# A change to a kernel

A Trainium2 kernel in raw Bass. Each change is traced through the code before it is run; then its result is given, and at the end why.

## The inputs

From the reference program:

~~~python
kernel_name = 'mk_prb_d4_jaxref_r8_0ba322'
~~~

The reference program's inputs, by name, type and shape:

~~~text
L0_attn_hidden_states: float32 [2, 512, 256]
L0_attn_Wq: float32 [256, 256]
L0_attn_bq: float32 [256]
L0_attn_Wk: float32 [256, 256]
L0_attn_bk: float32 [256]
L0_attn_Wv: float32 [256, 256]
L0_attn_bv: float32 [256]
L0_attn_Wo: float32 [256, 256]
L0_attn_bo: float32 [256]
L0_attn_truth_gate: float32 [1]
L0_attn_balance_gate: float32 [1]
L0_attn_order_gate: float32 [1]
L0_attn_justice_gate: float32 [1]
L0_attn_harmony_gate: float32 [1]
L0_ffn_w_gate: float32 [1024, 256]
L0_ffn_w_up: float32 [1024, 256]
L0_ffn_w_down: float32 [256, 1024]
L1_attn_Wq: float32 [256, 256]
L1_attn_Wk: float32 [256, 256]
L1_attn_Wv: float32 [256, 256]
L1_attn_Wo: float32 [256, 256]
L1_attn_Wg1: float32 [256, 16]
L1_attn_Wg2: float32 [16, 256]
L1_attn_norm_weight: float32 [256]
L1_ffn_gate_w: float32 [256, 8]
L1_ffn_w_gate: float32 [8, 256, 176]
L1_ffn_w_up: float32 [8, 256, 176]
L1_ffn_w_down: float32 [8, 176, 256]
L1_ffn_sw_gate: float32 [256, 352]
L1_ffn_sw_up: float32 [256, 352]
L1_ffn_sw_down: float32 [352, 256]
L2_attn_wq: float32 [256, 256]
L2_attn_wk: float32 [256, 64]
L2_attn_wv: float32 [256, 64]
L2_attn_wo: float32 [256, 256]
L2_ffn_router_weight: float32 [8, 256]
L2_ffn_router_bias: float32 [8]
L2_ffn_gate_up_proj: float32 [8, 256, 512]
L2_ffn_gate_up_proj_bias: float32 [8, 512]
L2_ffn_down_proj: float32 [8, 256, 256]
L2_ffn_down_proj_bias: float32 [8, 256]
L3_attn_memory: float32 [256, 128]
L3_attn_Wq: float32 [1024, 256]
L3_attn_Wk: float32 [1024, 128]
L3_attn_Wv: float32 [1024, 128]
L3_attn_Wo: float32 [256, 1024]
L3_attn_log_beta: float32 [8]
L3_attn_g_state: float32 [256]
L3_attn_b_state: float32 [256]
L3_attn_g_mem: float32 [128]
L3_attn_b_mem: float32 [128]
L3_ffn_gate_w: float32 [16, 256]
L3_ffn_expert_gate_up: float32 [16, 352, 256]
L3_ffn_expert_down: float32 [16, 256, 176]
L3_ffn_shared_gate_up: float32 [1408, 256]
L3_ffn_shared_down: float32 [256, 704]
L3_ffn_shared_gate_vec: float32 [1, 256]
~~~

## The kernel

This version passes the check below. Parts that the changes do not touch are left out, as marked.

~~~python
from contextlib import ExitStack
import concourse.bass as bass
from concourse import mybir
F32 = mybir.dt.float32
BF16 = mybir.dt.bfloat16
ALU = mybir.AluOpType
ACT = mybir.ActivationFunctionType
AX = mybir.AxisListType
P = 128
D = 256
KD = D // P
AREA = 17800
WAREA = 6144
B, S = 2, 512
TOK = B * S
NT = TOK // P
TPS = S // P
H, HD = 16, 16
GH = P // HD
NG = H // GH
VW = HD + 1
# ... lines 22 to 34 left out
def build(nc, a, out):
    with ExitStack() as ctx:
        def sb(name, shape, dt=F32):
            return ctx.enter_context(nc.sbuf_tensor(name, shape, dt))
# ... lines 39 to 42 left out
        def part(layer, shape, area=area, taken=taken, AREA=AREA):
            size = 1
            for k in shape[1:]:
                size *= k
            at = taken[layer]
            taken[layer] = at + size
            assert at + size <= AREA
            names = "abcd"[:len(shape) - 1]
            return area[:, at:at + size].rearrange(f"p ({' '.join(names)}) -> p {' '.join(names)}",
                                                   **dict(zip(names, shape[1:])))
        def wpart(layer, shape):
            return part(layer, shape, warea, wtaken, WAREA)
        def sem(name):
            return ctx.enter_context(nc.semaphore(name))
        bank = [ctx.enter_context(nc.psum_tensor(f"bank{i}", [P, 512], F32)) for i in range(8)]
        ident = sb("ident", [P, P])
        identb = sb("identb", [P, P], BF16)
        head_mask = sb("head_mask", [P, GH])
        causal = sb("causal", [P, P])
# ... lines 62 to 73 left out
        decay = wpart(0, [P, H, P])
        decay_q = sb("decay_q", [P, H])
        decay_k = sb("decay_k", [P, H])
        lam_chunk = sb("lam_chunk", [P, NG, P])
# ... lines 78 to 82 left out
        xnT = sb("xnT", [P, KD, TOK])
        xn = sb("xn", [P, 2, D])
        st6 = sb("st6", [P, NT, 6])
        mv = sb("mv", [P, NT, 2])
        rstd = sb("rstd", [P, NT])
# ... lines 88 to 99 stand in the diff
        probs = sb("probs", [P, NT, 16])
        comb = sb("comb", [P, NT, NE])
        combp = sb("combp", [P, NT, CR], BF16)
        combT = sb("combT", [CR, TOK], BF16)
# ... lines 104 to 116 left out
        phase_done = sem("phase_done")
        loaded = [sem(f"weights{n}_loaded") for n in range(4)]
        x_loaded = sem("x_loaded")
        phases = {}
        def barrier(eng):
            n = phases[eng.engine] = phases.get(eng.engine, 0) + 1
            eng.drain().then_inc(phase_done, 1)
            eng.wait_ge(phase_done, 4 * n)
        def mm(o, l, r, start=True, stop=True):
            return nc.tensor.matmul(o, l, r, start=start, stop=stop)
# ... lines 127 to 148 left out
        LS = {k: sem(k) for k in total(0)}
# ... lines 150 to 174 left out
        def scalar_norm(act, n):
            s, at = LS, AT[n]
            act.wait_ge(s["rstd_ready"], at["rstd_ready"] + 1)
            for t in range(NT):
                if t >= 2:
                    act.wait_ge(s["xn_T"], at["xn_T"] + t - 1)
                act.activation(xn[:, t % 2, :], x[:, t, :], ACT.Identity, bias=nmr[:, t:t + 1],
                               scale=rstd[:, t:t + 1]).then_inc(s["xn_ready"], 1)
        def tensor_norm(pe, n):
            s, at = LS, AT[n]
            for t in range(NT):
                pe.wait_ge(s["xn_ready"], at["xn_ready"] + t + 1)
                if t >= 2:
                    pe.wait_ge(s["xnT_ready"], at["xnT_ready"] + t - 1)
                for k in range(KD):
# ... lines 190 to 195 stand in the diff
            def turn(t):
                pe.wait_ge(s["qk_tok"], at["qk_tok"] + t + 1)
                if t >= 2:
                    pe.wait_ge(s["qk_copied"], at["qk_copied"] + t - 1)
                for c in range(4):
                    last = nc.tensor.transpose(bank[4 + t % 2][:, c * P:(c + 1) * P],
                                               tok[:, t % 2, c * P:(c + 1) * P], ident[:])
                last.then_inc(s["qk_T"], 1)
            for t in range(NT):
# ... lines 205 to 207 left out
                ts = slice(t * P, (t + 1) * P)
                for k in range(KD):
                    last = mm(bank[t % 2][:], xnT[:, k, ts], wqkv[n][:, k, 0:512], k == 0, k == KD - 1)
# ... lines 211 to 222 left out
        def vector_project(dve, n):
            s, at = LS, AT[n]
            for t in range(NT):
# ... lines 226 to 231 left out
                else:
                    src = qk[:]
                    if n == 1:
# ... lines 235 to 239 left out
                        src = tmp[:, 0, :]
                    sh = src.rearrange("p (h a e) -> p h a e", a=2, e=HD // 2)
                    oh = o.rearrange("p (h a e) -> p h a e", a=2, e=HD // 2)
                    mh = tmp[:, 1, :].rearrange("p (h a e) -> p h a e", a=2, e=HD // 2)
                    cs = [rope[:, n - 1, t % TPS, i, :].unsqueeze(1).to_broadcast([P, 2 * H, HD // 2]) for i in (0, 1)]
# ... lines 245 to 248 left out
                    dve.tensor_tensor(oh[:, :, 0, :], oh[:, :, 0, :], mh[:, :, 0, :], ALU.subtract)
                    dve.tensor_tensor(oh[:, :, 1, :], oh[:, :, 1, :], mh[:, :, 1, :], ALU.add)
                    dve.drain().then_inc(s["qk_tok"], 1)
                if n == 0:
# ... lines 253 to 259 stand in the diff
                                      tok[:, t % 2, D:].rearrange("p (h e) -> p h e", e=HD),
                                      decay_k[:].unsqueeze(2).to_broadcast([P, H, HD]), ALU.mult)
                dve.wait_ge(s["v_ready"], at["v_ready"] + t + 1)
                vb = bank[2 + t % 2]
# ... lines 264 to 287 stand in the diff
                    act.wait_ge(s["qk_ready"], at["qk_ready"] + t + 1)
                    if t >= 2:
                        act.wait_ge(s["qk_tok"], at["qk_tok"] + t - 1)
                    act.activation(th[:, t % 2, :], bank[t % 2][:], ACT.Tanh, scale=0.5).then_inc(silu_tanh, 1)
                    if t:
                        out_T(t - 1)
                else:
                    out_T(t)
# ... lines 296 to 302 stand in the diff
            s, at = LS, AT[n]
            for t in range(NT):
                if t >= 2:
                    pe.wait_ge(s["aoT_ready"], at["aoT_ready"] + t - 1)
                for k in range(KD):
                    last = nc.tensor.transpose(bank[t % 2][:, k * P:(k + 1) * P], ao[:, t, k * P:(k + 1) * P], ident[:])
# ... lines 309 to 312 left out
        def tensor_out_product(pe, n, t):
# ... lines 314 to 317 left out
            for k in range(KD):
                last = mm(bank[2 + t % 2][:, 0:D], aoT[:, k, t * P:(t + 1) * P], wo[n][:, k, :], k == 0, k == KD - 1)
            last.then_inc(s["o_ready"], 1)
        def scalar_out(act, n):
            s, at = LS, AT[n]
            for t in range(NT):
                act.wait_ge(s["ao_T"], at["ao_T"] + t + 1)
                act.activation(aoT[:, :, t * P:(t + 1) * P], bank[t % 2][:, 0:D].rearrange("p (k t) -> p k t", k=KD),
                               ACT.Copy).then_inc(s["aoT_ready"], 1)
        def vector_out(dve, n):
            s, at = LS, AT[n]
            if n == 0:
                dve.tensor_tensor(x[:], x[:], bo[:].unsqueeze(1).to_broadcast([P, NT, D]), ALU.add)
                dve.drain()
# ... lines 332 to 500 stand in the diff
        kn_ready = sem("kn_ready")
        row_ready = sem("row_ready")
        fac_ready = sem("fac_ready")
        gate_exp = sem("gate_exp")
        gates_ready = sem("gates_ready")
        order_ready = sem("order_ready")
        order_pos = sb("order_pos", [P, TPS])
        gt = sb("gt", [P, 16])
        def scalar_gates(act):
            act.wait_ge(loaded[0], LOADS[0])
            act.activation(gt[:, 0:5], gates[:], ACT.Exp, scale=-1.0).then_inc(gate_exp, 1)
            act.wait_ge(gates_ready, 1)
            act.activation(order_exp[:], order_pos[:], ACT.Exp, scale=gt[:, 7:8]).then_inc(order_ready, 1)
        def vector_gates(dve):
            dve.wait_ge(gate_exp, 1)
            dve.tensor_scalar(gt[:, 0:5], gt[:, 0:5], 1.0, None, ALU.add)
            dve.drain()
            dve.reciprocal(gt[:, 5:10], gt[:, 0:5])
            dve.drain()
            dve.tensor_scalar(cpair[:, 0, 1:2], gt[:, 8:9], -0.1 * HD ** -0.5, HD ** -0.5, ALU.mult, ALU.add)
            dve.memset(cpair[:, 0, 0:1], HD ** -0.5)
            dve.memset(cpair[:, 1, :], HD ** -0.5)
            dve.memset(half_neg[:], -0.5)
            dve.memset(half_pos[:], 0.5)
            dve.memset(comb[:], 0.0)
            dve.tensor_copy(identb[:], ident[:])
# ... lines 527 to 551 stand in the diff
            dve.drain()
            dve.tensor_tensor(rowu[:], rowu[:], lnz[:], ALU.subtract)
            dve.drain()
            dve.tensor_scalar(rowu[:], rowu[:], gt[:, 6:7], -0.1 / LN_S, ALU.mult, ALU.mult)
            dve.wait_ge(kn_ready, 1)
            dve.tensor_scalar(rowt[:], knorm[:], gt[:, 5:6], -0.01, ALU.mult, ALU.mult)
# ... lines 558 to 572 stand in the diff
            dve.tensor_tensor(rowt[:], rowc[:], lnz[:], ALU.subtract)
            dve.drain()
# ... lines 575 to 590 stand in the diff
        stmp = part(1, [P, NG, P])
        g1T = part(1, [P, TOK])[0:HD, :]
        gsig = part(1, [P, 2, D])
        ms = sb("ms", [P, NT, H])
        L1 = {k: sem(f"lin_{k}") for k in ("g1_ready", "g1_copied", "qx_ready", "qx_used", "sc_ready", "sc_masked",
                                            "own_ready", "own_read", "st_ready", "st_done", "gate_ready", "gate_th",
                                            "gate_read", "ms_ready", "ms_root")}
        def tensor_linear(pe):
            s = L1
            for c in range(2):
                for k in range(KD):
                    last = mm(bank[c][0:HD, :], wg1[:, k, :], xnT[:, k, c * 512:(c + 1) * 512], k == 0, k == KD - 1)
                last.then_inc(s["g1_ready"], 1)
            pe.wait_ge(s["g1_copied"], 2)
            for t in range(NT):
                first = t % TPS == 0
                ts = slice(t * P, (t + 1) * P)
                if t:
                    pe.wait_ge(s["gate_read"], t)
                mm(bank[7][:, 0:D], g1T[:, ts], wg2[:]).then_inc(s["gate_ready"], 1)
                for g in range(NG):
                    pe.wait_ge(s["qx_ready"], t * NG + g + 1)
# ... lines 613 to 619 stand in the diff
                    pe.wait_ge(s["own_read"], t)
# ... lines 621 to 638 stand in the diff
            for c in range(2):
                act.wait_ge(s["g1_ready"], c + 1)
                act.activation(g1T[:, c * 512:(c + 1) * 512], bank[c][0:HD, :], ACT.Copy).then_inc(s["g1_copied"], 1)
            for t in range(NT):
# ... lines 643 to 645 left out
                act.activation(gsig[:, t % 2, :], bank[7][:, 0:D], ACT.Tanh, scale=0.5).then_inc(s["gate_read"], 1)
        def vector_linear(dve):
            s = L1
            for t in range(NT):
                first = t % TPS == 0
                ts = slice(t * P, (t + 1) * P)
# ... lines 652 to 658 stand in the diff
                    dve.wait_ge(s["own_ready"], t)
                for g in range(NG):
                    dve.wait_ge(s["sc_ready"], t * NG + g + 1)
                    for c in range(2):
                        h = g * GH + 4 * c
# ... lines 664 to 667 left out
                new = bank[6][:, 0:D].rearrange("p (g e) -> p g e", g=NG)
                dve.tensor_tensor(stmp[:], new, own_block[:].unsqueeze(1).to_broadcast([P, NG, P]), ALU.mult)
                if first:
                    dve.drain()
                    dve.tensor_copy(state[:], stmp[:]).then_inc(s["st_done"], 1)
                else:
                    dve.tensor_tensor(state[:], state[:], lam_chunk[:], ALU.mult)
                    dve.drain()
                    dve.tensor_tensor(state[:], state[:], stmp[:], ALU.add).then_inc(s["st_done"], 1)
# ... lines 677 to 810 left out
        def sync_ffn(sp, n, first, count):
            s, at = LS, AT[n]
            base = sum(CHUNKS[:n])
            with sp.Fori(first, first + count) as p:
                sp.wait_ge(s["guA_used"], at["guA_used"] + p + 1)
                sp.dma_start(wgu[0][:], a["gu"][bass.ds(p * 2 + base, 1), :, :].rearrange("a p n -> (a p) n")).then_inc(s["guA_loaded"], 16)
                if n:
                    sp.dma_start(sel[0][:], a[f"sel{n}"][bass.ds(p * 2, 1), :, :].rearrange("a p n -> (a p) n")).then_inc(s["guA_loaded"], 16)
                sp.wait_ge(s["guB_used"], at["guB_used"] + p + 1)
                sp.dma_start(wgu[1][:], a["gu"][bass.ds(p * 2 + base + 1, 1), :, :].rearrange("a p n -> (a p) n")).then_inc(s["guB_loaded"], 16)
                if n:
                    sp.dma_start(sel[1][:], a[f"sel{n}"][bass.ds(p * 2 + 1, 1), :, :].rearrange("a p n -> (a p) n")).then_inc(s["guB_loaded"], 16)
                sp.wait_ge(s["down_used"], at["down_used"] + p + 1)
                sp.dma_start(wd[:], a["down"][bass.ds(p * 2 + base, 2), :, :].rearrange("a p n -> p a n")).then_inc(s["down_loaded"], 16)
# ... lines 825 to 829 left out
        def tensor_ffn_pair(pe, n, p):
            s, at = LS, AT[n]
            inc = 32 if n else 16
            def gate_up(u):
# ... lines 834 to 836 left out
                ts = slice(half * 512, half * 512 + 512)
# ... lines 838 to 870 left out
        def scalar_ffn_pair(act, n, p):
            s, at = LS, AT[n]
            for u in range(4):
                if n == 2:
                    act.wait_ge(s["gate_clipped"], at["gate_clipped"] + p * 4 + u + 1)
                    act.activation(th[:, u % 2, :], gl[:, u % 2, :], ACT.Tanh, scale=0.5 * 1.702).then_inc(s["tanh_ready"], 1)
                else:
                    act.wait_ge(s["gate_ready"], at["gate_ready"] + p * 4 + u + 1)
                    act.wait_ge(s["gate_used"], at["gate_used"] + p * 4 + u + 1)
                    act.activation(th[:, u % 2, :], bank[GB][:], ACT.Tanh, scale=0.5).then_inc(s["tanh_ready"], 1)
# ... lines 881 to 885 left out
        def vector_ffn_pair(dve, n, p):
            s, at = LS, AT[n]
            def unit(u):
                i = u % 2
                h = hT[:, u, :]
                if n == 2:
                    bias = [gu_bias[:, bass.ds(p * 2 + u % 2, 1), c:c + 1] for c in (0, 1)]
# ... lines 893 to 933 left out
        bias2_ready = sem("bias2_ready")
        bias2_added = sem("bias2_added")
        def tensor_bias2(pe):
            for t in range(NT):
# ... lines 938 to 940 left out
                mm(bank[t % 2][:, 0:D], cf[:, (t % 4) * P:(t % 4 + 1) * P], dbias[:]).then_inc(bias2_ready, 1)
# ... lines 942 to 972 left out
        N3 = {k: sem(f"mem_{k}") for k in ("stats", "rstd", "normed", "turned", "copied", "kv_ready", "kv_copied",
# ... lines 974 to 976 left out
        def scalar_norm3(act):
# ... lines 978 to 986 left out
            for m in range(2):
                act.activation(mem[:, m, :], mem[:, m, :], ACT.Identity, bias=nm3[:, NT + m:NT + m + 1],
                               scale=rs3[:, NT + m:NT + m + 1]).then_inc(N3["normed"], 1)
        def vector_norm3(dve):
# ... lines 991 to 1002 left out
            for t in range(NT):
                dve.wait_ge(N3["turned"], t + 1)
# ... lines 1005 to 1008 left out
            dve.wait_ge(N3["turned"], NT + 1)
# ... lines 1010 to 1029 left out
        def tensor_norm3(pe):
            for t in range(NT):
# ... lines 1032 to 1036 left out
                last.then_inc(N3["turned"], 1)
# ... lines 1038 to 1040 left out
            last.then_inc(N3["turned"], 1)
            pe.wait_ge(N3["copied"], NT + 1)
            for h in range(H3):
                if h >= 2:
                    pe.wait_ge(N3["kv_copied"], h - 1)
                mm(bank[4 + h % 2][:, 0:MEM], wk3[:, h * HD3:(h + 1) * HD3], memT[:]).then_inc(N3["kv_ready"], 1)
# ... lines 1047 to 1053 left out
        head3_ready = sem("mem_head_ready")
        head3_used = sem("mem_head_used")
# ... lines 1056 to 1091 left out
        def scalar_attention3(act, h):
            n = N3
            def take_xi(i, j):
                act.wait_ge(n["q_ready"], h * 8 + j + 1)
                act.activation(xi[i][:], bank[2 * i][:], ACT.Copy).then_inc(n["xi_ready"], 1)
            for i in range(2):
                take_xi(i, i)
            for st in range(STEPS3):
                for it in range(NEWTON + 1):
                    for i in range(2):
                        j = st * 2 + i
                        act.wait_ge(n["tau_ready"], h * 6 * (NEWTON + 1) + st * 2 * (NEWTON + 1) + it * 2 + i + 1)
                        for t in range(TPS):
                            if it < NEWTON:
                                act.activation(re3[:, i, t, :], sc3[i][:, t, :], ACT.Relu, bias=tau[:, i, t:t + 1],
                                               accum_out=s1[:, i, t:t + 1])
# ... lines 1108 to 1185 left out
        out_stored = sem("out_stored")
# ... lines 1187 to 1191 left out
        def _(sp):
            sp.dma_start(x[:], a["x"]).then_inc(x_loaded, 16)
            for n in range(4):
                if n == 3:
                    sp.wait_ge(phase_done, 4 * 13)
                for dst, name in loads[n]:
                    src = a[name]
                    if load_broadcast(name):
                        src = src.to_broadcast([P] + list(src.shape[1:]))
                    sp.dma_start(dst[:], src).then_inc(loaded[n], 16)
# ... lines 1202 to 1209 left out
        def ffn_loop(eng, pair, n, first=0, count=None):
# ... lines 1211 to 1298 left out
        def _(dve):
# ... lines 1300 to 1342 left out
            with dve.Fori(0, H3) as h:
# ... lines 1344 to 1348 left out
        def _(pool):
            pool.wait_ge(gates_ready, 1)
            for n in range(3):
                pool_norm(pool, n)
                barrier(pool)
                barrier(pool)
                if n == 0:
# ... lines 1356 to 1361 stand in the diff
                if n != 1:
                    barrier(pool)
# ... lines 1364 to 1406 left out
        for part in range(3):
# ... lines 1408 to 1412 left out
def kernel(**inputs):
# ... lines 1414 to 1421 left out
    def row(*names):
# ... lines 1423 to 1450 left out
    gu, bias = i["L2_ffn_gate_up_proj"], i["L2_ffn_gate_up_proj_bias"]
# ... lines 1452 to 1460 left out
    first = 0
    for n, (g, u, d, b) in enumerate(ffn):
        hidden, width = g.shape[1], CHUNKS[n] * P
        for at, w in ((0, g), (2 * P, u)):
# ... lines 1465 to 1482 left out
~~~

## The check

Each version is built for the chip and then run in the instruction-level simulator with its race detector on. The run must end, and the outputs must be finite and agree with the reference within bounds. A version can fail by a data race, a semaphore race, a deadlock, NaN or inf, wrong values, a read of memory that it has not written, or a refusal by the build. The simulator fills memory that was never written with NaN and refuses most reads of bytes that still belong to an earlier tile.

## Change 1, to the kernel above

~~~diff
--- before.py
+++ after.py
@@ -88,12 +88,12 @@
         nmr = sb("nmr", [P, NT])
         tok = sb("tok", [P, 2, 512])
         tmp = sb("tmp", [P, 2, 512])
-        qT = part(0, [P, NG, TOK])
-        kT = part(0, [P, NG, TOK])
-        v = part(0, [P, NT, H, VW])
+        qT = part(0, [P, B * NG, S])
+        kT = part(0, [P, B * NG, S])
+        v = part(0, [P, B * H + 2, TPS, VW])
         taken[1] = taken[0]
-        kdT = part(0, [P, NG, TOK])
-        raw = part(0, [P, NT, H, VW])
+        kdT = part(0, [P, B * NG, S])
+        raw = part(0, [P, B * H + 2, TPS, VW])
         ao = sb("ao", [P, NT, D])
         aoT = sb("aoT", [P, KD, TOK])
         logits = sb("logits", [P, NT, 16])
@@ -190,6 +190,15 @@
                     last = nc.tensor.transpose(bank[t % 2][:, k * P:(k + 1) * P], xn[:, t % 2, k * P:(k + 1) * P],
                                                ident[:])
                 last.then_inc(s["xn_T"], 1)
+        def heads_of(t):
+            b = t // TPS
+            return slice(b * H, (b + 1) * H)
+        def v_of(t, first=0, count=H):
+            at = 2 + t // TPS * H + first
+            return v[:, at:at + count, t % TPS, :]
+        def group_of(t):
+            b, c = t // TPS, t % TPS
+            return (slice(None), slice(b * NG, (b + 1) * NG), slice(c * P, (c + 1) * P))
         def tensor_project(pe, n):
             s, at = LS, AT[n]
             vw = wqkv[n].shape[2] - 512
@@ -253,7 +262,7 @@
                     dve.drain()
                     dve.tensor_tensor(tmp[:, 0, 0:D], tok[:, t % 2, D:], tok[:, t % 2, D:], ALU.mult)
                     dve.drain()
-                    dve.tensor_reduce(knorm[:, t, :], tmp[:, 0, 0:D].rearrange("p (h e) -> p h e", e=HD), AX.X, ALU.add)
+                    dve.tensor_reduce(knorm[:, heads_of(t), t % TPS], tmp[:, 0, 0:D].rearrange("p (h e) -> p h e", e=HD), AX.X, ALU.add)
                 if n == 1:
                     dve.drain()
                     dve.tensor_tensor(kd[:, t, :].rearrange("p (h e) -> p h e", e=HD),
@@ -264,24 +273,26 @@
                 if n == 0:
                     dve.tensor_tensor(tmp[:, 1, 0:D], vb[:, 0:D], bqkv[:, 512:], ALU.add)
                     dve.drain().then_inc(s["v_copied"], 1)
-                    dve.tensor_scalar(v[:, t, :, 0:HD], tmp[:, 1, 0:D].rearrange("p (h e) -> p h e", e=HD),
+                    dve.tensor_scalar(v_of(t)[:, :, 0:HD], tmp[:, 1, 0:D].rearrange("p (h e) -> p h e", e=HD),
                                       order_exp[:, t % TPS:t % TPS + 1], None, ALU.mult)
-                    dve.tensor_copy(v[:, t, :, HD], order_exp[:, t % TPS:t % TPS + 1].to_broadcast([P, H]))
+                    dve.tensor_copy(v_of(t)[:, :, HD], order_exp[:, t % TPS:t % TPS + 1].to_broadcast([P, H]))
                 elif n == 1:
-                    dve.tensor_copy(v[:, t, :, 0:HD], vb[:, 0:D].rearrange("p (h e) -> p h e", e=HD))
+                    dve.tensor_copy(v_of(t)[:, :, 0:HD], vb[:, 0:D].rearrange("p (h e) -> p h e", e=HD))
                     dve.tensor_copy(logits[:, t, 0:8], vb[:, D:D + 8]).then_inc(s["v_copied"], 1)
                 else:
-                    dve.tensor_copy(v[:, t, 0:4, 0:HD], vb[:, 0:64].rearrange("p (h e) -> p h e", e=HD))
+                    for r in range(4):
+                        dve.tensor_copy(v_of(t).rearrange("p (h r) e -> p h r e", r=4)[:, :, r, 0:HD],
+                                        vb[:, 0:64].rearrange("p (h e) -> p h e", e=HD))
                     dve.tensor_tensor(logits[:, t, 0:8], vb[:, D:D + 8], rbias[:], ALU.add).then_inc(s["v_copied"], 1)
             if n == 2:
-                dve.memset(v[:, :, 0:4, HD:VW], 1.0)
+                dve.memset(v[:, 2:, :, HD:VW], 1.0)
         def scalar_project(act, n):
             s, at = LS, AT[n]
             def out_T(t):
                 act.wait_ge(s["qk_T"], at["qk_T"] + t + 1)
                 src = bank[4 + t % 2][:].rearrange("p (q t) -> p q t", t=P)
-                act.activation(qT[:, :, t * P:(t + 1) * P], src[:, 0:NG, :], ACT.Copy)
-                act.activation(kT[:, :, t * P:(t + 1) * P], src[:, NG:, :], ACT.Copy)
+                act.activation(qT[group_of(t)], src[:, 0:NG, :], ACT.Copy)
+                act.activation(kT[group_of(t)], src[:, NG:, :], ACT.Copy)
                 act.drain().then_inc(s["qk_copied"], 1)
             for t in range(NT):
                 if n == 1:
@@ -296,7 +307,7 @@
             if n == 1:
                 out_T(NT - 1)
         silu_tanh = sem("silu_tanh")
-        knorm = sb("knorm", [P, NT, H])
+        knorm = sb("knorm", [P, B * H, TPS])
         kd = part(1, [P, NT, D])
         order_exp = sb("order_exp", [P, TPS])
         def tensor_out(pe, n):
@@ -332,169 +343,188 @@
             for t in range(NT):
                 dve.wait_ge(s["o_ready"], at["o_ready"] + t + 1)
                 dve.tensor_tensor(x[:, t, :], x[:, t, :], bank[2 + t % 2][:, 0:D], ALU.add).then_inc(s["o_added"], 1)
+        SB, FB, TB, OB = 0, 4, 6, 7
+        U = 2 * TPS
         qm = [part(0, [P, S]) for i in range(2)]
         eA = part(0, [P, 2, S])
         eP = [part(0, [P, S]) for i in range(2)]
         eT = [part(0, [P, S]) for i in range(2)]
-        row8 = sb("row8", [P, 3, 8])
-        nbias = sb("nbias", [P, 2, 2])
+        row8 = sb("row8", [P, 3, U])
+        nbias = sb("nbias", [P, 4, 2])
         cpair = sb("cpair", [P, 2, 2])
-        neg_max = sb("neg_max", [P, NT, H])
-        sum_exp = sb("sum_exp", [P, NT, H])
-        sum_es = sb("sum_es", [P, NT, H])
-        sum_diff = sb("sum_diff", [P, NT, H])
-        sum_s = sb("sum_s", [P, NT, H])
-        AS = {k: sem(k) for k in ("qm_ready", "score_ready", "diff_ready", "bias_ready",
-                                               "expP_ready", "scores_summed", "diff_read",
-                                               "mean_read", "turned", "eT_ready", "head_ready", "head_copied")}
-        UNITS = H * B * TPS
+        neg_max_all = sb("neg_max", [P, B * H + 2, TPS])
+        neg_max = neg_max_all[:, 2:, :]
+        sum_exp_all = sb("sum_exp", [P, B * H + 2, TPS])
+        sum_exp = sum_exp_all[:, 2:, :]
+        sum_es_all = sb("sum_es", [P, B * H + 2, TPS])
+        sum_es = sum_es_all[:, 2:, :]
+        sum_diff_all = sb("sum_diff", [P, B * H + 2, TPS])
+        sum_diff = sum_diff_all[:, 2:, :]
+        sum_s_all = sb("sum_s", [P, B * H + 2, TPS])
+        sum_s = sum_s_all[:, 2:, :]
+        AS = {k: sem(k) for k in ("qm_ready", "score_ready", "diff_ready", "bias_ready", "expP_ready",
+                                  "scores_summed", "diff_read", "mean_read", "turned", "eT_ready", "head_ready",
+                                  "head_copied")}
+        CREDIT = {"score_ready": 8, "diff_ready": 8, "expP_ready": 4, "scores_summed": 3, "diff_read": 2,
+                  "mean_read": 2, "turned": 1, "eT_ready": 1, "head_copied": 1}
+        TILES = H * B * TPS
         HEADS_AT = [dict.fromkeys(AS, 0), None,
-                    {k: H * B if k in ("qm_ready", "head_ready", "head_copied") else UNITS for k in AS}]
+                    dict.fromkeys(AS, TILES) | {"qm_ready": H * B, "head_ready": H * B + 1, "head_copied": H * B + 1,
+                                                "turned": TILES + 1, "eT_ready": TILES + 1}]
         def head_loops(eng, body):
-            with eng.Fori(0, B) as b:
-                with eng.Fori(0, NG) as g:
-                    with eng.Fori(0, GH // 2) as hp:
-                        body(b, g, hp, b * (NG * GH // 2) + g * (GH // 2) + hp)
+            with eng.Fori(0, B * NG) as bg:
+                with eng.Fori(0, GH // 2) as hp:
+                    body(bg, hp, bg * (GH // 2) + hp)
+        def head_credits(eng, n, names):
+            if n == 0:
+                for k in names:
+                    eng.drain().then_inc(AS[k], CREDIT[k])
         def tensor_heads(pe, n):
             s, at = AS, HEADS_AT[n]
-            def body(b, g, hp, i):
-                def score(u):
-                    hh, j = u // TPS, u % TPS
-                    if j == 0:
-                        pe.wait_ge(s["qm_ready"], at["qm_ready"] + i * 2 + hh + 1)
-                    w = S if n == 0 else (j + 1) * P
-                    q = qm[hh][:, j * P:(j + 1) * P]
-                    pe.wait_ge(s["expP_ready"], at["expP_ready"] + i * 8 + u + 1)
-                    if n == 0:
-                        pe.wait_ge(s["scores_summed"], at["scores_summed"] + i * 8 + u + 1)
-                    last = mm(bank[u % 2][:, 0:w], q, kT[:, bass.ds(g, 1), bass.ds(b * S, w)], True, n == 0)
-                    if n == 2:
-                        last = mm(bank[u % 2][:, j * P:w], ident[:], causal[:], False, True)
-                    last.then_inc(s["score_ready"], 1)
-                    if n == 0:
-                        pe.wait_ge(s["diff_read"], at["diff_read"] + i * 8 + u + 1)
-                        pe.wait_ge(s["mean_read"], at["mean_read"] + i * 8 + u + 1)
-                        last = mm(bank[2 + u % 2][:], q, kdT[:, bass.ds(g, 1), bass.ds(b * S, S)])
-                        last.then_inc(s["diff_ready"], 1)
-                def turn(u):
-                    j = u % TPS
-                    pe.wait_ge(s["expP_ready"], at["expP_ready"] + i * 8 + u + 3)
-                    pe.wait_ge(s["eT_ready"], at["eT_ready"] + i * 8 + u + 1)
-                    for c in range(TPS if n == 0 else j + 1):
-                        last = nc.tensor.transpose(bank[4 + u % 2][:, c * P:(c + 1) * P],
-                                                   eP[u % 2][:, c * P:(c + 1) * P], ident[:])
-                    last.then_inc(s["turned"], 1)
-                def weigh(u):
-                    hh, j = u // TPS, u % TPS
-                    pe.wait_ge(s["eT_ready"], at["eT_ready"] + i * 8 + u + 3)
-                    if j == 0:
-                        pe.wait_ge(s["head_copied"], at["head_copied"] + i * 2 + hh + 1)
-                    last_c = TPS - 1 if n == 0 else j
-                    for c in range(last_c + 1):
-                        head = g * GH + hp * 2 + hh if n == 0 else g * 2 + hp // 2
-                        last = mm(bank[6 + hh][:, j * VW:(j + 1) * VW], eT[u % 2][:, c * P:(c + 1) * P],
-                                  v[:, bass.ds(b * TPS + c, 1), bass.ds(head, 1), :], c == 0, c == last_c)
-                    if j == TPS - 1:
-                        last.then_inc(s["head_ready"], 1)
-                U = 2 * TPS
-                for u in range(U + 2):
-                    if u < U:
-                        score(u)
-                    if 1 <= u <= U:
-                        turn(u - 1)
-                    if u >= 2:
-                        weigh(u - 2)
+            head_credits(pe, n, ("score_ready", "diff_ready", "turned"))
+            def score(bg, i, u):
+                hh, j = u // TPS, u % TPS
+                if j == 0:
+                    pe.wait_ge(s["qm_ready"], at["qm_ready"] + i * 2 + hh + 1)
+                w = S if n == 0 else (j + 1) * P
+                q = qm[hh][:, j * P:(j + 1) * P]
+                pe.wait_ge(s["expP_ready"], at["expP_ready"] + i * U + u + 1)
+                if n == 0:
+                    pe.wait_ge(s["scores_summed"], at["scores_summed"] + i * U + u + 1)
+                last = mm(bank[SB + u % 4][:, 0:w], q, kT[:, bass.ds(bg, 1), 0:w], True, n == 0)
+                if n == 2:
+                    last = mm(bank[SB + u % 4][:, j * P:w], ident[:], causal[:], False, True)
+                last.then_inc(s["score_ready"], 1)
+                if n == 0:
+                    pe.wait_ge(s["diff_read"], at["diff_read"] + i * U + u + 1)
+                    pe.wait_ge(s["mean_read"], at["mean_read"] + i * U + u + 1)
+                    mm(bank[FB + u % 2][:], q, kdT[:, bass.ds(bg, 1), :]).then_inc(s["diff_ready"], 1)
+            def turn(i, u):
+                j = u % TPS
+                pe.wait_ge(s["expP_ready"], at["expP_ready"] + i * U + u + 5)
+                pe.wait_ge(s["eT_ready"], at["eT_ready"] + i * U + u + 2)
+                for c in range(TPS if n == 0 else j + 1):
+                    last = nc.tensor.transpose(bank[TB][:, c * P:(c + 1) * P], eP[u % 2][:, c * P:(c + 1) * P], ident[:])
+                last.then_inc(s["turned"], 1)
+            def weigh(i, u):
+                hh, j = u // TPS, u % TPS
+                pe.wait_ge(s["eT_ready"], at["eT_ready"] + i * U + u + 3)
+                if j == 0:
+                    pe.wait_ge(s["head_copied"], at["head_copied"] + i * 2 + hh + 2)
+                last_c = TPS - 1 if n == 0 else j
+                for c in range(last_c + 1):
+                    last = mm(bank[OB][:, j * VW:(j + 1) * VW], eT[u % 2][:, c * P:(c + 1) * P],
+                              v[:, bass.ds(i * 2 + hh + 2, 1), c, :], c == 0, c == last_c)
+                if j == TPS - 1:
+                    last.then_inc(s["head_ready"], 1)
+            def body(bg, hp, i):
+                for u in range(U):
+                    score(bg, i, u)
+                    turn(i, u - 1)
+                    weigh(i, u - 2)
+            pe.wait_ge(s["mean_read" if n == 0 else "head_copied"], at["mean_read" if n == 0 else "head_copied"] + 1)
             head_loops(pe, body)
+            end = B * H // 2
+            turn(end, -1)
+            weigh(end, -2)
+            weigh(end, -1)
+        def pool_heads(pool, n):
+            s, at = AS, HEADS_AT[n]
+            def body(bg, hp, i):
+                for hh in range(2):
+                    k = "diff_ready" if n == 0 else "score_ready"
+                    pool.wait_ge(s[k], at[k] + (i * 2 + hh) * TPS + TPS)
+                    pool.tensor_tensor(qm[hh], qT[:, bass.ds(bg, 1), :].rearrange("p a s -> p (a s)"),
+                                       head_mask[:, bass.ds(hp * 2 + hh, 1)].to_broadcast([P, S]), ALU.mult
+                                       ).then_inc(s["qm_ready"], 1)
+            head_loops(pool, body)
         def scalar_heads(act, n):
             s, at = AS, HEADS_AT[n]
-            if n == 0:
-                act.drain().then_inc(s["expP_ready"], 2)
-            if n == 0:
-                act.drain().then_inc(s["diff_read"], 2)
-            def body(b, g, hp, i):
-                for u in range(2 * TPS):
+            head_credits(act, n, ("expP_ready", "diff_read"))
+            def body(bg, hp, i):
+                for u in range(U):
                     hh, j = u // TPS, u % TPS
                     w = S if n == 0 else (j + 1) * P
-                    row = b * TPS + j
-                    head = g * GH + hp * 2 + hh
-                    act.wait_ge(s["bias_ready"], at["bias_ready"] + i * 8 + u + 1)
+                    row = (slice(None), bass.ds(i * 2 + hh + 2, 1), slice(j, j + 1))
+                    act.wait_ge(s["bias_ready"], at["bias_ready"] + i * U + u + 1)
                     if n == 0:
-                        act.activation(eA[:, u % 2, :], bank[u % 2][:], ACT.Exp, bias=nbias[:, u % 2, 0:1],
-                                       scale=HD ** -0.5,
-                                       accum_out=sum_exp[:, bass.ds(row, 1), bass.ds(head, 1)])
-                    act.wait_ge(s["turned"], at["turned"] + i * 8 + u + 1)
-                    act.activation(eP[u % 2][:, 0:w], bank[u % 2][:, 0:w], ACT.Exp, bias=nbias[:, u % 2, 1:2],
+                        act.wait_ge(s["scores_summed"], at["scores_summed"] + i * U + u + 3)
+                        act.activation(eA[:, u % 2, :], bank[SB + u % 4][:], ACT.Exp, bias=nbias[:, u % 4, 0:1],
+                                       scale=HD ** -0.5, accum_out=sum_exp_all[row])
+                    act.wait_ge(s["turned"], at["turned"] + i * U + u + 1)
+                    act.activation(eP[u % 2][:, 0:w], bank[SB + u % 4][:, 0:w], ACT.Exp, bias=nbias[:, u % 4, 1:2],
                                    scale=cpair[:, n // 2, 1:2]).then_inc(s["expP_ready"], 1)
                     if n == 0:
-                        act.wait_ge(s["mean_read"], at["mean_read"] + i * 8 + u + 3)
-                        act.activation(bank[2 + u % 2][:, 0:S - 1], bank[2 + u % 2][:, 0:S - 1], ACT.Abs,
-                                       accum_out=sum_diff[:, bass.ds(row, 1), bass.ds(head, 1)]).then_inc(s["diff_read"], 1)
+                        act.wait_ge(s["mean_read"], at["mean_read"] + i * U + u + 3)
+                        act.activation(bank[FB + u % 2][:, 0:S - 1], bank[FB + u % 2][:, 0:S - 1], ACT.Abs,
+                                       accum_out=sum_diff_all[row]).then_inc(s["diff_read"], 1)
             head_loops(act, body)
         def vector_heads(dve, n):
             s, at = AS, HEADS_AT[n]
-            if n == 0:
-                dve.drain().then_inc(s["scores_summed"], 2)
-                dve.drain().then_inc(s["mean_read"], 2)
-            if n == 0:
-                dve.drain().then_inc(s["head_copied"], 2)
-            if n == 0:
-                dve.drain().then_inc(s["eT_ready"], 2)
-            def body(b, g, hp, i):
-                def mask(hh):
-                    dve.tensor_scalar(qm[hh][:], qT[:, bass.ds(g, 1), bass.ds(b * S, S)],
-                                      head_mask[:, bass.ds(hp * 2 + hh, 1)], None, ALU.mult).then_inc(s["qm_ready"], 1)
-                def maximum(u):
-                    hh, j = u // TPS, u % TPS
-                    w = S if n == 0 else (j + 1) * P
-                    dve.wait_ge(s["score_ready"], at["score_ready"] + i * 8 + u + 1)
-                    dve.tensor_reduce(row8[:, 0, u:u + 1], bank[u % 2][:, 0:w], AX.X, ALU.max, negate=True)
-                    dve.drain()
-                    dve.tensor_tensor(nbias[:, u % 2, :], row8[:, 0, u:u + 1].to_broadcast([P, 2]),
-                                      cpair[:, n // 2, :], ALU.mult).then_inc(s["bias_ready"], 1)
+            for z in (eP[1], eT[0], eT[1], v[:, 0:2, :, :], bank[OB][:, 0:TPS * VW], bank[SB + 3][:], eA[:, 1, :],
+                      row8[:]):
+                dve.memset(z, 0.0)
+            head_credits(dve, n, ("head_copied", "eT_ready", "scores_summed", "mean_read"))
+            if n == 2:
+                dve.drain()
+            def maximum(i, u):
+                j = u % TPS
+                w = S if n == 0 else (j + 1) * P
+                dve.wait_ge(s["score_ready"], at["score_ready"] + i * U + u + 9)
+                dve.tensor_reduce(row8[:, 0, u:u + 1], bank[SB + u % 4][:, 0:w], AX.X, ALU.max, negate=True)
+                dve.drain()
+                dve.tensor_tensor(nbias[:, u % 4, :], row8[:, 0, u:u + 1].to_broadcast([P, 2]), cpair[:, n // 2, :],
+                                  ALU.mult).then_inc(s["bias_ready"], 1)
+                if n == 0:
+                    dve.wait_ge(s["diff_ready"], at["diff_ready"] + i * U + u + 9)
+                    dve.tensor_copy(row8[:, 2, u:u + 1], bank[FB + u % 2][:, S - 1:S]).then_inc(s["mean_read"], 1)
+            def entropy(i, u):
+                dve.wait_ge(s["expP_ready"], at["expP_ready"] + i * U + u + 5)
+                dve.tensor_tensor_reduce(eA[:, u % 2, :], eA[:, u % 2, :], bank[SB + u % 4][:], 1.0, 0.0, ALU.mult,
+                                         ALU.add, row8[:, 1, u % U:u % U + 1]).then_inc(s["scores_summed"], 1)
+            def copy_T(i, u):
+                j = u % TPS
+                w = S if n == 0 else (j + 1) * P
+                dve.wait_ge(s["turned"], at["turned"] + i * U + u + 3)
+                dve.tensor_copy(eT[u % 2][:, 0:w], bank[TB][:, 0:w]).then_inc(s["eT_ready"], 1)
+            def copy_head(i, hh):
+                dve.wait_ge(s["head_ready"], at["head_ready"] + i * 2 + hh + 2)
+                dve.tensor_copy(raw[:, bass.ds(i * 2 + hh + 2, 1), :, :],
+                                bank[OB][:, 0:TPS * VW].rearrange("p (o j e) -> p o j e", o=1, e=VW)
+                                ).then_inc(s["head_copied"], 1)
+            def keep(q, stat, i):
+                dve.tensor_copy(stat[:, bass.ds(i * 2 + 2, 2), :], row8[:, q, :].rearrange("p (h j) -> p h j", j=TPS))
+            def body(bg, hp, i):
+                for u in range(U):
+                    if u == 2:
+                        copy_head(i, -1)
+                    if u == TPS + 2:
+                        copy_head(i, 0)
+                    maximum(i, u)
                     if n == 0:
-                        dve.wait_ge(s["diff_ready"], at["diff_ready"] + i * 8 + u + 1)
-                        dve.tensor_copy(row8[:, 2, u:u + 1], bank[2 + u % 2][:, S - 1:S]).then_inc(s["mean_read"], 1)
-                def entropy(u):
-                    hh, j = u // TPS, u % TPS
-                    dve.wait_ge(s["expP_ready"], at["expP_ready"] + i * 8 + u + 3)
-                    dve.tensor_tensor_reduce(eA[:, u % 2, :], eA[:, u % 2, :], bank[u % 2][:], 1.0, 0.0, ALU.mult, ALU.add,
-                                             row8[:, 1, u:u + 1]
-                                             ).then_inc(s["scores_summed"], 1)
-                def copy_T(u):
-                    j = u % TPS
-                    w = S if n == 0 else (j + 1) * P
-                    dve.wait_ge(s["turned"], at["turned"] + i * 8 + u + 3)
-                    dve.tensor_copy(eT[u % 2][:, 0:w], bank[4 + u % 2][:, 0:w]).then_inc(s["eT_ready"], 1)
-                def copy_head(hh):
-                    dve.wait_ge(s["head_ready"], at["head_ready"] + i * 2 + hh + 1)
-                    dve.tensor_copy(raw[:, bass.ds(b * TPS, TPS), bass.ds(g * GH + hp * 2 + hh, 1), :],
-                                    bank[6 + hh][:, 0:TPS * VW].rearrange("p (j o e) -> p j o e", o=1, e=VW)
-                                    ).then_inc(s["head_copied"], 1)
-                for hh in range(2):
-                    mask(hh)
-                for u in range(2 * TPS + 2):
-                    if u < 2 * TPS:
-                        maximum(u)
-                    if n == 0 and 1 <= u <= 2 * TPS:
-                        entropy(u - 1)
-                    if 2 <= u:
-                        copy_T(u - 2)
-                    if u == TPS + 3:
-                        copy_head(0)
-                copy_head(1)
+                        entropy(i, u - 1)
+                    copy_T(i, u - 1)
+                    if n == 0 and u == 0:
+                        keep(1, sum_es_all, i - 1)
                 if n == 0:
                     dve.drain()
-                    for q, stat in enumerate((neg_max, sum_es, sum_s)):
-                        dve.tensor_copy(stat[:, bass.ds(b * TPS, TPS), bass.ds(g * GH + hp * 2, 2)],
-                                        row8[:, q, :].rearrange("p (h j) -> p j h", j=TPS))
+                    keep(0, neg_max_all, i)
+                    keep(2, sum_s_all, i)
+                    dve.drain()
+            head_loops(dve, body)
+            end = B * H // 2
             if n == 0:
-                dve.drain().then_inc(s["turned"], 2)
-            head_loops(dve, body)
-        rowc = sb("rowc", [P, NT, H])
-        rowt = sb("rowt", [P, NT, H])
-        rowu = sb("rowu", [P, NT, H])
-        lnz = sb("lnz", [P, NT, H])
-        rfac = sb("rfac", [P, NT, H])
+                entropy(end, -1)
+            copy_T(end, -1)
+            if n == 0:
+                dve.drain()
+                keep(1, sum_es_all, end - 1)
+            copy_head(end, -1)
+        rowc = sb("rowc", [P, B * H, TPS])
+        rowt = sb("rowt", [P, B * H, TPS])
+        rowu = sb("rowu", [P, B * H, TPS])
+        lnz = sb("lnz", [P, B * H, TPS])
+        rfac = sb("rfac", [P, B * H, TPS])
         half_pos = sb("half_pos", [P, NT * H])
         zeros = sb("zeros", [P, 1])
         lnz_ready = sem("lnz_ready")
@@ -527,25 +557,23 @@
             dve.drain().then_inc(gates_ready, 1)
             dve.wait_ge(order_ready, 1)
         def vector_diffs(dve):
-            for g in range(NG):
-                for b in range(B):
-                    o = b * S
-                    dve.tensor_tensor(kdT[:, g, o:o + S - 1], kT[:, g, o + 1:o + S], kT[:, g, o:o + S - 1], ALU.subtract)
-                    dve.tensor_reduce(kdT[:, g, o + S - 1:o + S], kT[:, g, o:o + S], AX.X, ALU.add)
+            for bg in range(B * NG):
+                dve.tensor_tensor(kdT[:, bg, 0:S - 1], kT[:, bg, 1:S], kT[:, bg, 0:S - 1], ALU.subtract)
+                dve.tensor_reduce(kdT[:, bg, S - 1:S], kT[:, bg, :], AX.X, ALU.add)
         def pool_rows(pool):
-            pool.tensor_tensor(knorm[:].rearrange("p t h -> p (t h)"), knorm[:].rearrange("p t h -> p (t h)"),
+            pool.tensor_tensor(knorm[:].rearrange("p h t -> p (h t)"), knorm[:].rearrange("p h t -> p (h t)"),
                                half_pos[:], ALU.pow).then_inc(kn_ready, 1)
         def scalar_rows(act):
-            act.activation(lnz[:], sum_exp[:], ACT.Ln).then_inc(lnz_ready, 1)
+            act.activation(lnz[:], sum_exp, ACT.Ln).then_inc(lnz_ready, 1)
             act.wait_ge(row_ready, 1)
             act.activation(rfac[:], rowt[:], ACT.Exp).then_inc(fac_ready, 1)
         def vector_rows(dve):
             isq = HD ** -0.5
-            dve.reciprocal(rowu[:], sum_exp[:])
-            dve.drain()
-            dve.tensor_tensor(rowu[:], rowu[:], sum_es[:], ALU.mult)
-            dve.drain()
-            dve.tensor_tensor(rowu[:], rowu[:], neg_max[:], ALU.add)
+            dve.reciprocal(rowu[:], sum_exp)
+            dve.drain()
+            dve.tensor_tensor(rowu[:], rowu[:], sum_es, ALU.mult)
+            dve.drain()
+            dve.tensor_tensor(rowu[:], rowu[:], neg_max, ALU.add)
             dve.wait_ge(lnz_ready, 1)
             dve.drain()
             dve.tensor_scalar(rowu[:], rowu[:], isq, None, ALU.mult)
@@ -558,15 +586,15 @@
             dve.drain()
             dve.tensor_tensor(rowc[:], rowu[:], rowt[:], ALU.add)
             dve.drain()
-            dve.tensor_scalar(rowu[:], sum_s[:], gt[:, 8:9], 0.1 * isq / S, ALU.mult, ALU.mult)
+            dve.tensor_scalar(rowu[:], sum_s, gt[:, 8:9], 0.1 * isq / S, ALU.mult, ALU.mult)
             dve.drain()
             dve.tensor_tensor(rowc[:], rowc[:], rowu[:], ALU.add)
             dve.drain()
-            dve.tensor_scalar(rowt[:], sum_diff[:], gt[:, 9:10], -0.1 * isq / (S - 1), ALU.mult, ALU.mult)
+            dve.tensor_scalar(rowt[:], sum_diff, gt[:, 9:10], -0.1 * isq / (S - 1), ALU.mult, ALU.mult)
             dve.drain()
             dve.tensor_tensor(rowc[:], rowc[:], rowt[:], ALU.add)
             dve.drain()
-            dve.tensor_scalar(rowu[:], neg_max[:], cpair[:, 0, 1:2], -1.0, ALU.mult, ALU.mult)
+            dve.tensor_scalar(rowu[:], neg_max, cpair[:, 0, 1:2], -1.0, ALU.mult, ALU.mult)
             dve.drain()
             dve.tensor_tensor(lnz[:], rowc[:], rowu[:], ALU.add)
             dve.drain()
@@ -575,16 +603,17 @@
             dve.tensor_tensor(rowt[:], rowt[:], rowu[:], ALU.add).then_inc(row_ready, 1)
             dve.wait_ge(fac_ready, 1)
             for t in range(NT):
-                dve.tensor_tensor(raw[:, t, :, :], raw[:, t, :, :], rfac[:, t, :].unsqueeze(2).to_broadcast([P, H, VW]),
-                                  ALU.mult)
+                r = raw[:, 2:, :, :][:, heads_of(t), t % TPS, :]
+                dve.tensor_tensor(r, r, rfac[:, heads_of(t), t % TPS].unsqueeze(2).to_broadcast([P, H, VW]), ALU.mult)
             dve.drain()
             vector_divide(dve)
         def vector_divide(dve):
-            dve.reciprocal(rowu[:], raw[:, :, :, HD])
-            dve.drain()
-            for t in range(NT):
-                dve.tensor_tensor(ao[:, t, :].rearrange("p (h e) -> p h e", e=HD), raw[:, t, :, 0:HD],
-                                  rowu[:, t, :].unsqueeze(2).to_broadcast([P, H, HD]), ALU.mult)
+            dve.reciprocal(rowu[:], raw[:, 2:, :, HD])
+            dve.drain()
+            for t in range(NT):
+                dve.tensor_tensor(ao[:, t, :].rearrange("p (h e) -> p h e", e=HD),
+                                  raw[:, 2:, :, :][:, heads_of(t), t % TPS, 0:HD],
+                                  rowu[:, heads_of(t), t % TPS].unsqueeze(2).to_broadcast([P, H, HD]), ALU.mult)
         qx = part(1, [P, 2, GH, P])
         sD = [part(1, [P, 4 * P]) for i in range(4)]
         state = part(1, [P, NG, P])
@@ -613,7 +642,7 @@
                     if t:
                         pe.wait_ge(s["sc_masked"], 2 * ((t - 1) * NG + g + 1))
                     for c in range(2):
-                        last = mm(bank[2 * g + c][:], kT[:, g, ts],
+                        last = mm(bank[2 * g + c][:], kT[group_of(t)][:, g, :],
                                   qx[:, g, 4 * c:4 * c + 4, :].rearrange("p h t -> p (h t)"))
                     last.then_inc(s["sc_ready"], 1)
                 if t:
@@ -621,18 +650,18 @@
                 if not first:
                     pe.wait_ge(s["st_done"], t)
                     for g in range(NG):
-                        mm(bank[5][:, g * P:(g + 1) * P], qT[:, g, ts], state[:, g, :])
+                        mm(bank[5][:, g * P:(g + 1) * P], qT[group_of(t)][:, g, :], state[:, g, :])
                 for g in range(NG):
                     pe.wait_ge(s["sc_masked"], 2 * (t * NG + g + 1))
                     for hh in range(GH):
                         h = g * GH + hh
                         last = mm(bank[4][:, h * HD:(h + 1) * HD], sD[2 * g + hh // 4][:, (hh % 4) * P:(hh % 4 + 1) * P],
-                                  v[:, t, h, 0:HD])
+                                  v_of(t, h, 1)[:, 0, 0:HD])
                 last.then_inc(s["own_ready"], 1)
                 if t:
                     pe.wait_ge(s["st_done"], t)
                 for g in range(NG):
-                    last = mm(bank[6][:, g * P:(g + 1) * P], kd[:, t, g * P:(g + 1) * P], v[:, t, g * GH:(g + 1) * GH, 0:HD])
+                    last = mm(bank[6][:, g * P:(g + 1) * P], kd[:, t, g * P:(g + 1) * P], v_of(t, g * GH, GH)[:, :, 0:HD])
                 last.then_inc(s["st_ready"], 1)
         def scalar_linear(act):
             s = L1
@@ -652,7 +681,7 @@
                 for g in range(NG):
                     if t:
                         dve.wait_ge(s["sc_ready"], (t - 1) * NG + g + 1)
-                    dve.tensor_tensor(qx[:, g, :, :], qT[:, g, ts].unsqueeze(1).to_broadcast([P, GH, P]),
+                    dve.tensor_tensor(qx[:, g, :, :], qT[group_of(t)][:, g, :].unsqueeze(1).to_broadcast([P, GH, P]),
                                       head_mask[:].unsqueeze(2).to_broadcast([P, GH, P]), ALU.mult
                                       ).then_inc(s["qx_ready"], 1)
                 if t:
@@ -1356,6 +1385,8 @@
                     barrier(pool)
                 if n == 1:
                     pool_linear(pool)
+                else:
+                    pool_heads(pool, n)
                 barrier(pool)
                 if n == 0:
                     pool_rows(pool)
~~~

### Trace

1. Hunks in order.
- Layout: `qT`, `kT`, `kdT` become [P, 4, 512]; `v` and `raw` become [P, 34, 4, 17], with two pad heads in front.
- New `heads_of`, `v_of`, `group_of`.
- Projection: `knorm`, `v`, `qT`, `kT` are written through the helpers; for n = 2 each kv head is copied four times.
- `knorm` becomes [P, 32, 4].
- Heads block: scores in banks 0-3, differences in 4-5, transposes in 6, output in 7. `CREDIT`, `HEADS_AT`, padded statistics, a pipeline running across iterations, DVE memsets, masks moved to Pool.
- Row arithmetic, `vector_diffs`, `vector_divide` and the linear layer are re-indexed; Pool calls `pool_heads` for n = 0 and 2.

2. Layout. Does each token tile land where it is read? For t = 5, b = 1, c = 1: `group_of` gives groups 2:4, columns 128:256; `v_of` gives heads 18:34, slot 1. PE reads `v[:, bass.ds(i * 2 + hh + 2, 1), c, :]`; i = 8, hh = 0 gives 18, the first head of b = 1. bg = i // 4 = 2 agrees. Last index 15*2+1+2 = 33, inside 34. The smallest, i = 0, hh = -1, is 1, a pad. `raw` is written at 1 for the first `copy_head(0, -1)`. In bounds.

3. Space. Each of `v` and `raw` grows by 2*4*17 = 136 words inside `area`; five statistics grow 32 bytes each and `nbias` 16 bytes. The growth is small, and the full total cannot be formed because other parts are left out.

4. Pool operands. `qm[hh]`, `qT` and `head_mask` are SBUF, so the rule that GpSimd cannot touch PSUM is met. Reuse of `qm[hh]`: n = 0 waits `diff_ready` for (2i+hh)*4+4, with 8 credits, so tile (2(i-1)+hh)*4+3 is done. That is the last reader of the old mask. For n = 2, `score_ready` is at 128+8 = 136 already and the first two waits ask for 132 and 136. This closes.

5. Credits for n = 0. Tiles are 16*8 = 128.
- `score(u)` waits `scores_summed` >= u+1. With 3 credits and entropy starting at -1, the count after entropy(u-4) is 3+(u-2) = u+1, so bank u%4 is free.
- `eA[u%2]`: ACT waits u+3, reached by entropy(u-2).
- `turn(u)` waits `expP_ready` u+5 = 4+(u+1), and `eT_ready` u+2, reached by copy_T(u-1). Bank 6 is safe.
- `weigh(u)` waits `eT_ready` u+3, reached by copy_T(u). `eT[u%2]` is overwritten by copy_T(u) after turn(u), which PE issues one step after weigh(u-2); the Trainium skill's TensorE page states matmuls complete in program order.
- `weigh` at j = 0 waits the previous `copy_head`.

Is there a cycle? DVE step 2 begins with `copy_head(i, -1)`, needing weigh(-1) in PE step 1, needing copy_T(-1) in DVE step 0. PE step 1 also needs expP(0), which needs `bias_ready` from DVE step 0. No cycle.

6. Semaphore owners. Each credit now comes from the engine that increments the name later: PE for `score_ready`, `diff_ready`, `turned`; ACT for `expP_ready`, `diff_read`; DVE for the other four. `qm_ready` belongs to Pool alone. No mixed owners.

7. First reads in n = 0. PE step 0 reads `eP[1]` in turn(-1) and `eT[0]`, `v` pad 1 in weigh(-2). DVE memsets them. Is PE held? `pe.wait_ge(s["mean_read" ...], 0 + 1)` is met only by the last DVE credit, `dve.drain()` with +2, after every memset. Held.

8. DVE reads of its own results, n = 0. At u = 0: `entropy(i, -1)` writes `row8[:, 1, 7]`; `copy_T(i, -1)` follows; then `keep(1, sum_es_all, i - 1)` reads `row8[:, 1, :]`. Is there a drain or a wait that proves entropy done? `maximum` drains earlier, before entropy. `copy_T` waits `turned`, and turn(-1) waits only `expP_ready` and `eT_ready`, neither of which follows from this entropy's `scores_summed`; score(3), which waits for it, is issued later. So nothing orders the write before the read. The VectorE page says the engine's pipeline flush does not make a same-engine read-after-write safe, and that one intervening op removed the stale reads it measured; copy_T is such an op, so values may survive, but no ordering exists. The epilogue has `dve.drain()` before the same `keep`; the body has none. An unordered access pair.

9. Counts carried into n = 2.
- `head_copied`: credit 1 + 32 in bodies + 1 at the end = 34; base 33.
- `eT_ready` and `turned`: 1 + 128 + 1 = 130; base 129.
- `expP_ready`: 4 + 128 = 132; base 128.
- `head_ready`: 32 + 1 = 33; base 33.

The bases agree with the constants.

10. Start of n = 2. DVE again runs the memsets of `eP[1]`, `eT[0]`, `eT[1]`, the `v` pads, `bank[OB]` and others. `head_credits` does nothing for n = 2; `if n == 2: dve.drain()` increments no semaphore. What holds PE? `pe.wait_ge(s["head_copied"], 33 + 1)` asks for 34, a value standing since n = 0 ended. It holds nothing.

Next, `score(0, 0, 0)` waits `qm_ready` 33, which Pool gives without any DVE event since its wait of 132 is met, and `expP_ready` 129, met. `turn(0, -1)` waits `expP_ready` 128-1+5 = 132, met, and `eT_ready` 129-1+2 = 130, met. It reads `eP[1]` by transposes. `weigh(0, -2)` waits `eT_ready` 129-2+3 = 130, met; j = 2, so no `head_copied` wait. It reads `eT[0]` and `v` pad 1 and writes `bank[7]`. PE meets its first dependence on DVE only at u = 1, where turn(0) needs ACT's exp of tile 0, hence `bias_ready`.

Could the barrier cover it? A barrier before the phase orders neither engine against the other inside it, and the memsets are the first statements of `vector_heads` itself. So DVE writes and PE reads of `eP[1]`, `eT[0]` and the pads are unordered, and `bank[7]` has two writers on different engines, which the Trainium skill's PSUM page names as a collision when simultaneous.

11. Remaining hunks. Row arithmetic uses matching [P, 32, 4] shapes; `vector_divide` reads `raw[:, 2:, :, HD]`, also [P, 32, 4]. The linear layer's `v_of(t, h, 1)[:, 0, 0:HD]` is [P, 16]. Nothing further turns up.

12. Weighing. Step 8 is met first, in the first layer; step 10 holds on any schedule, since a wait already satisfied leaves PE and DVE without an edge. Both are missing orderings of memory accesses with the race detector on. No deadlock, bounds fault or count fault precedes them. The forecast is a data race.

Verdict before the run: it fails with a data race (chance of passing: 4 in 100).

### Result

The version failed with a data race.

~~~text
RaceCondition: Single-core race (core 0)
READ(row8) without proper synchronization with prior op WRITE(row8) which is DVE instruction #101, but this READ is only synchronized with DVE instructions through #98.
Prior Instruction I-3760 : DVE TENSOR_TENSOR_REDUCE wait:S[expP_ready]>=R[DVE_tmp_3757] out=[dt.float32@area_set+12304:[[17800, 128], [1, 512]], dt.float32@row8_set+15:[[24, 128], [1, 1]]] in=[dt.float32@area_set+12304:[[17800, 128], [1, 512]], dt.float32@bank3_set:[[512, 128], [1, 512]], 0, 1] isa_opcode=174 verify=True op_name=TENSOR_TENSOR_REDUCE rd1_en=True subdim=0 shape=CustomDveShape.TTSS imm2=0.0 row=1 perf_max=0 stateful=False 
Current Instruction I-3765 : DVE TensorCopy out=[dt.float32@sum_es_set:R[DVE_tmp_3776][[136, 128], [1, 8]]] in=[dt.float32@row8_set+8:[[24, 128], [1, 8]]] 
~~~

## Trying a fix

Step 8 found it: I-3760 is `entropy(i, -1)` writing `row8` at offset 15, instruction #101, and I-3765 is `keep(1, sum_es_all, i - 1)`, synchronized only through #98. A drain before that `keep` cures it; the missing edge of step 10 is mended through `head_copied`.

~~~diff
--- before.py
+++ after.py
@@ -370,5 +370,5 @@
         TILES = H * B * TPS
         HEADS_AT = [dict.fromkeys(AS, 0), None,
-                    dict.fromkeys(AS, TILES) | {"qm_ready": H * B, "head_ready": H * B + 1, "head_copied": H * B + 1,
+                    dict.fromkeys(AS, TILES) | {"qm_ready": H * B, "head_ready": H * B + 1, "head_copied": H * B + 2,
                                                 "turned": TILES + 1, "eT_ready": TILES + 1}]
         def head_loops(eng, body):
@@ -467,5 +467,5 @@
             head_credits(dve, n, ("head_copied", "eT_ready", "scores_summed", "mean_read"))
             if n == 2:
-                dve.drain()
+                dve.drain().then_inc(s["head_copied"], 1)
             def maximum(i, u):
                 j = u % TPS
@@ -506,4 +506,5 @@
                     copy_T(i, u - 1)
                     if n == 0 and u == 0:
+                        dve.drain()
                         keep(1, sum_es_all, i - 1)
                 if n == 0:
~~~

The drain puts the write of `row8` before its copy. For n = 2 the standing 34 of `head_copied` becomes 35 only after the memsets, and PE's first wait now asks for 34 + 1. The first `weigh` at j = 0 asks for 36, met by `copy_head(0, -1)`, so no cycle arises. The risk is a left-out use of that count, or a further race hidden behind the first. Chance of passing: 80 in 100.

The patched version passed the check.

The pass confirms that the missing edge at `row8` no longer stops the check; the `head_copied` hunks were not tested alone, and the patched version was not run on a chip. The patch cures the fault. It adds two orderings: for n = 0 DVE drains once more per iteration, and for n = 2 PE's start waits for the memsets. `keep` could instead stand between `maximum(i, 1)`, which drains, and `entropy(i, 0)`, but only with a further ordering such as a drain after it, since `entropy(i, 0)` overwrites `row8[:, 1, 0]`, which `keep` reads; that placement was not run.

## Why change 1 failed

The rule comes from the message and from the Trainium skill's VectorE page: queue order on the Vector engine does not make a same-engine read-after-write safe. The earlier kernel had `dve.drain()` before its copies into the statistics at the end of the body; the change moved this copy to the next iteration without one.

On a chip harm is unlikely: the same page measured that one intervening DVE op removes the stale read, and `copy_T` stands between. This instruction pair was not run there.

The trace in hindsight. Step 8 decided it: it names the exact pair, word `row8[:, 1, 7]`, the missing drain and why `copy_T`'s wait proves nothing.

Step 10's second fault was not reached by the failing run. By the code it is real: `head_copied` ends n = 0 at 1 + 32 + 1 = 34, and PE's wait for 33 + 1 was already met. The patched version does not have it: the drain after the memsets increments `head_copied` and the base is raised to 34, so PE waits for 35, which only that drain supplies. No run tested this part alone.

Step 3 left the space total open; no space error appeared.

To carry over. When a Vector-engine copy of collected results moves to another step of a pipelined loop, check that a drain or a wait proving the last producer stands between that producer and the copy. When start-up code runs a second time, check that the wait guarding it asks for a count not already reached.
